# A change to a kernel

A Trainium2 kernel in raw Bass. Each change is traced through the code before it is run; then its result is given, and at the end why.

## The inputs

From the reference program:

~~~python
kernel_name = 'mk_conv_preact_d2_conv_nchw16_35c695'
~~~

The reference program's inputs, by name, type and shape:

~~~text
x: float32 [8, 16, 512, 512]
L0_conv_w_fft_real: float32 [16, 16, 3, 3, 3]
L0_conv_w_fft_imag: float32 [16, 16, 3, 3, 3]
L0_conv_rot_w: float32 [3, 16]
L0_conv_rot_b: float32 [3]
L0_conv_bn_gamma: float32 [3]
L0_conv_bn_beta: float32 [3]
L1_conv_weight: float32 [16, 16, 3, 3]
~~~

## The kernel

This version passes the check below. Parts that the changes do not touch are left out, as marked.

~~~python
from contextlib import ExitStack
import concourse.bass as bass
from concourse import mybir
F32 = mybir.dt.float32
F16 = mybir.dt.float16
BF16 = mybir.dt.bfloat16
ALU = mybir.AluOpType
ACT = mybir.ActivationFunctionType
AX = mybir.AxisListType
B, C, H, W = 8, 16, 512, 512
P = 128
NPIX = H * W
GROUP = 2
K3 = 27
PITCH = W // 2 + 1
TROWS = H // 4 + 1
FOUT = TROWS * PITCH
FIN = (TROWS + 1) * PITCH + 1
BANK = 512
CB = 2
CH = CB * BANK
NFULL = FOUT // CH
NCH = NFULL + 1
TAIL = FOUT - NFULL * CH
TWIN = FIN - NFULL * CH
ROWS_CH = 4
NS = 6
RING = NS * CH
NP = 3
STEPS = 2 * NCH
THIRD = NCH // NP
AHEAD = 6
LAG = 5
HEAD = 5
SUM_LAG = 7
PRIMED = 8
LEAD = 8
GN_EPS, BN_EPS = 1e-5, 1e-5
YS = 16.0
WS = 64.0
QS = 1.0 / (2 * YS) ** 2
PXP = NPIX // P
ACHUNK = 2048
NACH = PXP * C // ACHUNK
ASLOTS = 8
AROUND = 4
ABLK = ACHUNK // P
AS = 2.0 ** -8
_COLS = [("mask_g", 128), ("fold", 16), ("gm", 128), ("rep", 128), ("pair", 16), ("id16", 16),
         ("ones", 128), ("id0", 256), ("id1", 256), ("pmask", 2), ("row0", 1), ("rown", 1),
         ("u", 9), ("v", 9), ("cm", 4), ("sm", 3)]
COL = {}
# ... lines 53 to 56 left out
NCONST = _at
def conv_program(nc, x_pix, x_tiles, wf, rotw, small, w1band, consts, out):
    ctx = ExitStack()
    with ctx:
        def sb(name, shape, dt=F32):
            return ctx.enter_context(nc.sbuf_tensor(name, shape, dt))
        def sem(name):
            return ctx.enter_context(nc.semaphore(name))
        img = sb("img", [P, LEAD + FIN + 1])
        nat = sb("nat", [P, 2, RING + 2], F16)
        shf = sb("shf", [P, NS, 2, CH + 2], F16)
        wc = sb("wc", [P, 2, 2, 2, 2, 64], F16)
        cst = sb("cst", [P, NCONST])
        w32 = sb("w32", [P, 256])
        w132 = sb("w132", [P, 256])
        wtmp = sb("wtmp", [P, 256])
        stats = sb("stats", [P, (CB * NFULL + 1) * 6])
        gnp = sb("gnp", [P, 4, B])
        cur = sb("cur", [P, 2, 4])
        sm = sb("sm", [P, 32])
        smallp = sb("smallp", [P, 9])
        rw = sb("rw", [C, 3])
        wfs = sb("wfs", [2 * K3, 256])
        zc = sb("zc", [P, 320])
        zt = sb("zt", [2 * K3, 9 * B])
        zu = sb("zu", [2 * K3, 9 * B])
        tapsb = sb("tapsb", [9 * B, 256])
        zero = sb("zero", [P, 16], F16)
        zerof = sb("zerof", [P, PITCH])
        eps = sb("eps", [P, 1])
        ps = ctx.enter_context(nc.psum_tensor("ps", [P, 8, 512], F32))
        ahi = nat.rearrange("p f n -> p (f n)")[:, 0:AROUND * ABLK * (P + 2)].rearrange(
            "p (s k c) -> p s k c", s=AROUND, k=ABLK)
        alo = shf.rearrange("p q f n -> p (q f n)")[:, 0:AROUND * ACHUNK].bitcast(BF16).rearrange(
            "p (s k c) -> p s k c", s=AROUND, k=ABLK)
        taps = nc.dram_tensor("taps_scratch", [B, C, 5, 5, C], F32).ap()
        o = LEAD + AHEAD * CH
        apix = img[:, o:o + ASLOTS * ACHUNK].rearrange("p (s n) -> p s n", s=ASLOTS)
        o += ASLOTS * ACHUNK
        gmask = img[:, o:o + B * P].rearrange("p (b q) -> p b q", b=B)
        o += B * P
# ... lines 98 to 106 left out
        def c(name, parts=P):
            a, z = COL[name]
            return cst[0:parts, a:z]
# ... lines 110 to 123 left out
        x_in = [sem(f"x_in{s}") for s in range(NS)]
        w_in = sem("w_in")
        cur_ready = sem("cur_ready")
        y_act = sem("y_act")
        img_wrapped = sem("img_wrapped")
        sums_done = sem("sums_done")
        upper_done = sem("upper_done")
        y_ready = sem("y_ready")
        hi_ready = sem("hi_ready")
        lo_ready = sem("lo_ready")
        shf_in = [sem(f"shf_in{s}") for s in range(NS)]
        w_ready = sem("w_ready")
        pe_done = sem("pe_done")
        evac_done = sem("evac_done")
        st_in = sem("st_in")
        st_pe = sem("st_pe")
        st_var = sem("st_var")
        st_std = sem("st_std")
        out_done = [sem(f"out_done{s}") for s in range(NP)]
        y_raw = sem("y_raw")
        lo_part = sem("lo_part")
# ... lines 145 to 147 left out
        passed = sem("passed")
        def hold(eng, signal, value):
            eng.wait_ge(signal, value)
            eng.sem_inc(passed, 1)
        block = ctx.enter_context(nc.Block())
        def taps_out(eng, b, signal):
            for row in range(3):
                eng.dma_start(taps[b, :, 1 + row, 1:4, :].rearrange("c q o -> q c o"),
                              tapsb[9 * b + 3 * row:9 * b + 3 * row + 3, :].rearrange("q (c o) -> q c o", c=C)
                              ).then_inc(signal, 16)
        def step(b, layer, i, r):
            return b * STEPS + layer * NCH + i * NS + r
        def ring(layer, r):
            return (layer * NCH + r) % NS
        def rounds(b, layer, i, r):
            return b * (STEPS // NS) + i + (layer * NCH + r) // NS
        def shf_count(b, layer, i, r):
            s = ring(layer, r)
            both, lower = [(n + (s == NS - 1)) * 16 for n in (2, 1)]
            used0, used1 = len(range(s, NCH, NS)), len(range((s - NCH) % NS, NCH, NS))
            first = lower if s < HEAD else both
            layer0 = first + both * (used0 - 1)
            before = b * (layer0 + lower * used1)
            k = i + r // NS
            return before + (first + both * k if layer == 0 else layer0 + lower * (k + 1))
        def upper_count(b, layer, i, r):
            return b * (HEAD + NCH) + layer * HEAD + i * NS + r + 1
        def x_count(b, i, r):
            return 16 * (b * (6 if r % NS < 3 else 5) + i + r // NS + 1)
        def by_act(r):
            return r % 3 == 2
        def width_of(n):
            return TAIL if n == NFULL else CH
        def image_after(b):
            return nc.s_assert_within(b + 1, 1, B - 1, skip_runtime_bounds_check_because="b < B - 1 here")
        def image_before(b):
            return nc.s_assert_within(b - 1, 0, B - 1, skip_runtime_bounds_check_because="b > 0 here")
        @block.sync
        def _(sp):
            for dst, src in ((cst[:, :], consts), (rw[:, :], rotw), (smallp[:, :], small),
                             (wfs[:, :], wf), (w132[:, :], w1band)):
                sp.dma_start(dst, src).then_inc(const_in, 16)
            with sp.Fori(0, B) as b:
                with sp.Fori(0, NACH // ASLOTS) as jj:
# ... lines 192 to 203 left out
            def load_weights(b, parts):
                for half in range(2):
                    for r in range(2):
                        if 2 * half + r not in parts:
                            continue
                        for ci in range(2):
                            g = ((half * 2 + r) * 2 + ci) * C
                            for rows, m in (((r, 4), 0),) if half == 0 else (((2 + r, 2), 0), ((r, 2), 128)):
                                sp.dma_start(w32[g:g + C, m:m + 64 * rows[1]].rearrange("c (a m) -> c a m", m=64),
                                             taps[b, :, rows[0]:rows[0] + rows[1], ci:ci + 4, :].rearrange(
                                                 "c a q o -> c a (q o)")).then_inc(w_in, 16)
            taps_out(sp, 0, zdma)
            hold(sp, zdma, 16 * 4)
            load_weights(0, range(4))
            def load_x(b, i, r, width=CH):
                hold(sp, out_done[r % NP], 16 * (b * THIRD + i * 2 + r // NP + 1))
                n = i * NS + r
                sp.dma_start(img[:, bass.ds(LEAD + n * CH, width)], x_tiles[b, :, bass.ds(n * CH, width)]
                             ).then_inc(x_in[r % NS], 16)
            def make_shifted(b, layer, i, r, last=False):
                s = ring(layer, r)
                base, width = s * CH, (TAIL if last else CH) + 1
                hold(sp, lo_ready, step(b, layer, i, r) + (1 if last else 2))
                if layer == 0 and not (type(i) is int and i == 0 and r < HEAD):
                    sp.dma_start(shf[64:128, s, :, 0:width], nat[64:128, :, base:base + width]).then_inc(shf_in[s], 16)
                cuts = [0, width] if s < NS - 1 else [0, min(CH - PITCH, width // 2 if last else CH), width]
                for a, z in zip(cuts[:-1], cuts[1:]):
                    src = (base + PITCH + a) % RING
                    sp.dma_start(shf[0:64, s, :, a:z], nat[0:64, :, src:src + z - a]).then_inc(shf_in[s], 16)
            def store(b, i, r, width=CH):
                hold(sp, evac_done, step(b, 1, i, r) + 1 + PRIMED)
                hold(sp, out_done[r % NP], 16 * (b * THIRD + i * 2 + r // NP + THIRD))
                n = i * NS + r
                sp.dma_start(out[b, :, bass.ds(n * CH, width)], img[:, bass.ds(LEAD + n * CH, width)]
                             ).then_inc(out_done[r % NP], 16)
            def store_late(b, k):
                n = NCH - LAG + k
                store(b, 0, n, width_of(n))
            with sp.Fori(0, B) as b:
                for n in range(NS):
                    make_shifted(b, 0, 0, n)
                    if n < LAG:
                        with sp.If(b > 0):
                            store_late(image_before(b), n)
                    load_x(b, 0, n + AHEAD)
                with sp.Fori(1, 4) as i:
                    for r in range(NS):
                        load_x(b, i, r + AHEAD)
                        make_shifted(b, 0, i, r)
                for n in range(24, NCH):
                    if n + AHEAD < NCH:
                        load_x(b, 0, n + AHEAD, CH if n + AHEAD < NFULL else TWIN)
                    make_shifted(b, 0, 0, n, last=(n == NFULL))
                for n in range(NS):
                    make_shifted(b, 1, 0, n)
                    if n < 4:
                        with sp.If(b < B - 1):
                            if n == 0:
                                hold(sp, w_ready, 2 * b + 2)
                                hold(sp, taps_rest, 16 * 3 * (B - 1))
                            load_weights(image_after(b), (n,))
                    if n >= LAG:
                        store(b, 0, n - LAG)
                with sp.Fori(1, 3) as i:
                    for r in range(NS):
                        make_shifted(b, 1, i, r)
                        if r >= LAG:
                            store(b, i, r - LAG)
                        else:
                            store(b, i - 1, r + NS - LAG)
                for n in range(18, NCH):
                    make_shifted(b, 1, 0, n, last=(n == NFULL))
                    store(b, 0, n - LAG)
                    if n % 2 == 0 and n < 18 + 2 * AHEAD:
                        with sp.If(b < B - 1):
                            load_x(image_after(b), 0, (n - 18) // 2)
            for k in range(LAG):
                store_late(B - 1, k)
            for r in range(NP):
                sp.wait_ge(out_done[r], 16 * (B + 1) * THIRD)
        @block.tensor
        def _(pe):
            pe.sem_inc(pe_done, NS)
            pe.sem_inc(a_gram, AROUND)
            pe.wait_ge(a_zero, 1)
            with pe.Fori(0, B // 2) as bb:
                for h in range(2):
                    b = bb * 2 + h
                    accs = [ps[:, 2 * part + h, 0:P + 1] for part in range(2)]
                    pe.wait_ge(a_mask, b + 1)
                    for acc in accs:
                        nc.tensor.matmul(acc, zerof[:, 0:P], zerof[:, 0:P + 1], start=True, stop=False)
                    with pe.Fori(0, NACH // ASLOTS) as jj:
                        for s in range(ASLOTS):
                            pe.wait_ge(a_lo, b * NACH + jj * ASLOTS + s + 1 + ASLOTS)
                            for q in range(ABLK):
                                rhs = ahi[:, s % AROUND, q, 0:P + 1]
# ... lines 301 to 305 left out
                    mm.then_inc(zpe, 1)
            def mm(out_, lhs, rhs, last=True):
                m = nc.tensor.matmul(out_, lhs, rhs, start=True, stop=True)
                if last:
                    m.then_inc(zpe, 1)
            pe.wait_ge(const_in, 16 * 5)
            pe.wait_ge(zve, Z_SUMS)
            for h in range(2):
                mm(ps[0:C, 2 + h, 0:512], c("fold"), gmask[:, 4 * h:4 * h + 4, :].rearrange("p b q -> p (b q)"), False)
            mm(ps[0:C, 4, 0:B], c("fold"), colsum)
            pe.wait_ge(zve, Z_MOM)
            mm(ps[0:C, 4, 16:32], c("pair", C), zc[0:C, 0:16])
            pe.wait_ge(zve, Z_WA)
            for b in range(B):
                mm(ps[0:C, 4, 64 + 3 * b:67 + 3 * b], gram[:, b, :], zc[0:C, 72 + 3 * b:75 + 3 * b], b == B - 1)
            pe.wait_ge(zve, Z_FORMS)
            mm(ps[:, 5, 0:72], c("ones", C), zc[0:C, 96:168], False)
            mm(ps[:, 5, 128:152], c("rep", C), zc[0:C, 40:64])
            pe.wait_ge(zve, Z_T)
            mm(ps[0:9 * B, 6, 0:256], zt[:, :], wfs[:, :])
            def chunk(b, layer, i, r, width=CH, last=False):
                t = step(b, layer, i, r)
                s = ring(layer, r)
                pe.wait_ge(lo_ready, t + (1 if last else 2))
                pe.wait_ge(evac_done, t + 1 - NP + PRIMED)
                pe.wait_ge(shf_in[s], shf_count(b, layer, i, r))
                if layer == 1 or (type(i) is int and i == 0 and r < HEAD):
                    pe.wait_ge(upper_done, upper_count(b, layer, i, r))
                for q in range((width + BANK - 1) // BANK):
                    w = min(BANK, width - q * BANK)
                    k = 0
                    for whl, xhl in ((0, 0), (1, 0), (0, 1)):
                        for dj in range(2):
                            for kind in range(2):
                                at_ = q * BANK + dj
                                tiles = shf[:, s, xhl, at_:at_ + w] if kind else \
                                    nat[:, xhl, s * CH + at_:s * CH + at_ + w]
                                done = nc.tensor.matmul(
                                    ps[64 * kind:64 * kind + 64, CB * (s % NP) + q, 0:w],
                                    wc[:, layer, whl, kind, dj, :], tiles, start=(k == 0), stop=(k == 5))
                            k += 1
                done.then_inc(pe_done, 1)
            with pe.Fori(0, B) as b:
                for layer in range(2):
                    if layer == 1:
                        pe.wait_ge(st_in, b + 1)
                        nc.tensor.matmul(ps[:, 6, 0:2], c("gm"), sm[:, 2:4], start=True, stop=True).then_inc(st_pe, 1)
                    hold(pe, w_ready, 2 * b + layer + 2)
                    for r in range(NS):
                        chunk(b, layer, 0, r)
                    with pe.Fori(1, 5) as i:
                        for r in range(NS):
                            chunk(b, layer, i, r)
                    for n in range(30, NCH):
                        chunk(b, layer, 0, n, width_of(n), last=(n == NFULL))
        @block.scalar
        def _(act):
            act.sem_inc(evac_done, PRIMED)
            with act.Fori(0, B) as b:
                with act.Fori(0, NACH // ASLOTS) as jj:
                    for s in range(ASLOTS):
                        act.wait_ge(a_in[s], 16 * (b * (NACH // ASLOTS) + jj + 1))
                        act.wait_ge(a_gram, b * NACH + jj * ASLOTS + s + 1)
                        nc.scalar.activation(ahi[:, s % AROUND, :, 0:P], apix[:, s, :].rearrange("p (k c) -> p k c", c=P),
                                             ACT.Identity, scale=AS).then_inc(a_hi, 1)
            act.wait_ge(zve, Z_VAR)
            nc.scalar.activation(zc[0:C, 64:72], zc[0:C, 32:40], ACT.Sqrt).then_inc(zac, 1)
            act.wait_ge(zve, Z_BNVAR)
            nc.scalar.activation(zc[:, 176:179], zc[:, 172:175], ACT.Sqrt).then_inc(zac, 1)
            act.wait_ge(zve, Z_ANGLE)
            nc.scalar.activation(zc[:, 232:240], zc[:, 224:232], ACT.Tanh).then_inc(zac, 1)
            act.wait_ge(zve, Z_COSARG)
            nc.scalar.activation(zc[:, 248:256], zc[:, 240:248], ACT.Sin).then_inc(zac, 1)
            act.wait_ge(zve, Z_PHASE)
            nc.scalar.activation(zc[:, 272:288], zc[:, 256:272], ACT.Sin).then_inc(zac, 1)
            def y0(b, i, r, width=CH):
                if by_act(r):
                    if type(i) is int and i == 0 and r == 2:
                        act.wait_ge(cur_ready, b + 1)
                    hold(act, x_in[r % NS], x_count(b, i, r))
                    chunk = img[:, bass.ds(LEAD + (i * NS + r) * CH, width)]
                    nc.scalar.activation(chunk, chunk, ACT.Identity, bias=cur[:, 0, 3:4], scale=cur[:, 0, 1:2]
                                         ).then_inc(y_act, 1)
            def round_hi(b, layer, i, r, width=CH):
                t = step(b, layer, i, r)
                s = ring(layer, r)
                act.wait_ge(y_ready, t + 1)
                hold(act, pe_done, t + 1)
                nc.scalar.activation(nat[:, 0, s * CH:s * CH + width],
                                     img[:, bass.ds(LEAD + (i * NS + r) * CH, width)], ACT.Identity
                                     ).then_inc(hi_ready, 1)
            def evacuate(b, layer, i, r, width=CH):
                hold(act, pe_done, step(b, layer, i, r) + 1 + NS)
                at_ = CB * (ring(layer, r) % NP)
                banks = ps[:, at_:at_ + CB, :].rearrange("p a b -> p (a b)")
                nc.scalar.activation(img[:, bass.ds(LEAD + (i * NS + r) * CH, width)], banks[:, 0:width],
                                     ACT.Identity, bias=cur[:, layer, 0:1], scale=1.0 / (YS * WS)
                                     ).then_inc(evac_done, 1)
            with act.Fori(0, B) as b:
                for layer in range(2):
                    for n in range(NS):
                        if layer == 0 and n == 0:
                            y0(b, 0, 2)
                        round_hi(b, layer, 0, n)
                        if n >= LAG:
                            evacuate(b, layer, 0, n - LAG)
                        elif layer == 0:
                            with act.If(b > 0):
                                evacuate(image_before(b), 1, 0, NCH - LAG + n, width_of(NCH - LAG + n))
                        if layer == 0 and n > 0:
                            y0(b, 0, n + 2)
                    with act.Fori(1, 5) as i:
                        for r in range(NS):
                            round_hi(b, layer, i, r)
                            if r >= LAG:
                                evacuate(b, layer, i, r - LAG)
                            else:
                                evacuate(b, layer, i - 1, r + NS - LAG)
                            if layer == 0:
                                y0(b, i, r + 2)
                    for n in range(30, NCH):
                        round_hi(b, layer, 0, n, TWIN if n == NFULL else CH)
                        evacuate(b, layer, 0, n - LAG)
                        if layer == 0 and n + 2 < NCH:
                            y0(b, 0, n + 2, TWIN if n + 2 == NFULL else CH)
                    if layer == 0:
                        for n in range(NCH - LAG, NCH):
                            evacuate(b, 0, 0, n, width_of(n))
                        act.wait_ge(st_var, b + 1)
                        nc.scalar.activation(sm[:, 8:9], sm[:, 6:7], ACT.Sqrt, bias=eps[:, 0:1], scale=-QS
                                             ).then_inc(st_std, 1)
            for n in range(NCH - LAG, NCH):
                evacuate(B - 1, 1, 0, n, width_of(n))
        @block.gpsimd
        def _(pool):
            G = nc.gpsimd
            img_rows = img[:, LEAD:LEAD + TROWS * PITCH].rearrange("p (r s) -> p r s", s=PITCH)
            early = (NFULL - 1) * CH // PITCH
            def wrap(b, k, a, z):
                G.tensor_tensor(z, a, z, ALU.add).then_inc(pool_step, 1)
                hold(pool, pool_step, 6 * b + 2 * k + 1)
                return G.tensor_copy(a, z)
            pool.wait_ge(zve, Z_TAPS)
            pool.wait_ge(zdma, 16)
            for b in range(1, B):
                taps_out(pool, b, taps_rest)
            with pool.Fori(0, B) as b:
                for k, (lo, hi) in enumerate(((0, early), (early, TROWS))):
                    pool.wait_ge(sums_done, 2 * b + k + 1)
                    wrap(b, k, img_rows[:, lo:hi, 0], img_rows[:, lo:hi, PITCH - 1]).then_inc(pool_step, 1)
                pool.wait_ge(pool_step, 6 * b + 4)
                wrap(b, 2, img_rows[:, 0, :], img_rows[:, TROWS - 1, :]).then_inc(pool_step, 1)
                pool.wait_ge(pool_step, 6 * b + 6)
                pool.sem_inc(img_wrapped, 1)
        @block.vector
        def _(ve):
            V = nc.vector
# ... lines 463 to 473 left out
            with ve.Fori(0, B // 2) as bb:
                for h in range(2):
                    b = bb * 2 + h
                    with ve.Fori(0, NACH // ASLOTS) as jj:
                        for s in range(ASLOTS):
                            ve.wait_ge(a_hi, b * NACH + jj * ASLOTS + s + 1)
                            V.scalar_tensor_tensor(alo[:, s % AROUND, :, :], apix[:, s, :].rearrange("p (k c) -> p k c", c=P),
                                                   AS, ahi[:, s % AROUND, :, 0:P], ALU.mult, ALU.subtract).then_inc(a_lo, 1)
                    ve.wait_ge(zpe, b + 1)
                    V.tensor_copy(gtmp, ps[:, h, 0:P]).then_inc(a_part, 1)
                    V.tensor_copy(gcol[:, 0:1], ps[:, h, P:P + 1]).then_inc(a_part, 1)
                    ve.wait_ge(a_part, 3 * b + 2)
                    V.scalar_tensor_tensor(gtmp, ps[:, 2 + h, 0:P], 2.0, gtmp, ALU.mult, ALU.add).then_inc(a_part, 1)
                    V.tensor_tensor(colsum[:, bass.ds(b, 1)], ps[:, 2 + h, P:P + 1], gcol[:, 0:1], ALU.add)
                    hold(ve, a_part, 3 * b + 3)
# ... lines 489 to 491 left out
            def link(ins):
                count[0] += 1
                ins.then_inc(zve, 1)
                ve.wait_ge(zve, count[0])
                return count[0]
            pe_steps = [B]
            act_steps = [0]
            def after_pe():
                pe_steps[0] += 1
                ve.wait_ge(zpe, pe_steps[0])
            def after_act():
                act_steps[0] += 1
                ve.wait_ge(zac, act_steps[0])
            def at(k, n):
                assert k == n, (k, n)
# ... lines 507 to 527 left out
            def newton(inv, std, var, tmp):
                link(V.reciprocal(inv, std))
                link(V.tensor_tensor(tmp, inv, inv, ALU.mult))
                link(V.tensor_tensor(tmp, tmp, var, ALU.mult))
                link(V.tensor_scalar(tmp, tmp, -0.5, 1.5, ALU.mult, ALU.add))
                link(V.tensor_tensor(inv, inv, tmp, ALU.mult))
# ... lines 534 to 555 left out
            def bo(a):
                return a.rearrange("p (b o) -> p b o", o=3)
            def ob(a):
                return a.rearrange("p (b o) -> p o b", o=3)
# ... lines 560 to 611 left out
            def by_image(a):
                return a.unsqueeze(2).to_broadcast([n2, B, 9])
            def by_tap(a):
                return a.unsqueeze(1).to_broadcast([n2, B, 9])
# ... lines 616 to 622 left out
            PER_IMAGE = 3 + 1 + 2 + 3 + 1 + 3
            mark = [0]
            def chain(ins, b):
                mark[0] += 1
                ins.then_inc(dve_step, 1)
                ve.wait_ge(dve_step, b * PER_IMAGE + mark[0] + 3)
            def weights(b, layer, w):
                chain(V.scalar_tensor_tensor(wtmp[:, :], c("id0" if layer == 0 else "id1"), cur[:, layer, 2:3], w,
                                             ALU.mult, ALU.add), b)
                for kind in range(2):
                    src = wtmp[:, 128 * kind:128 * kind + 128].rearrange("p (a d m) -> p a d m", a=2, d=2)
                    hi, lo = [wc[:, layer, part, kind].rearrange("p d (a m) -> p a d m", a=2) for part in range(2)]
                    chain(V.tensor_copy(hi, src), b)
                    ins = V.tensor_tensor(lo, src, hi, ALU.subtract)
                ins.then_inc(w_ready, 1)
            def normalize(dst, src, layer):
                return V.tensor_scalar(dst, src, cur[:, layer, 0:1], cur[:, layer, 1:2], ALU.subtract, ALU.mult)
            def split_lo(b, layer, i, r, width=CH):
                s = ring(layer, r)
                ve.wait_ge(hi_ready, step(b, layer, i, r) + 1)
                lo = V.tensor_tensor(nat[:, 1, s * CH:s * CH + width],
                                     img[:, bass.ds(LEAD + (i * NS + r) * CH, width)],
                                     nat[:, 0, s * CH:s * CH + width], ALU.subtract)
                if s == 0:
                    lo.then_inc(lo_part, 1)
                    ve.wait_ge(lo_part, rounds(b, layer, i, r) + 1)
                    V.tensor_copy(nat[:, :, RING:RING + 1], nat[:, :, 0:1]).then_inc(lo_ready, 1)
                else:
                    lo.then_inc(lo_ready, 1)
            def y0(b, i, r, width=CH):
                if by_act(r):
                    return
                ve.wait_ge(x_in[r % NS], x_count(b, i, r))
                chunk = img[:, bass.ds(LEAD + (i * NS + r) * CH, width)]
                normalize(chunk, chunk, 0).then_inc(y_raw, 1)
            def zero_edge(b, i, r, last=False):
                n = i * NS + r
                rows = 3 if last else ROWS_CH
                if by_act(r):
                    ve.wait_ge(y_act, b * THIRD + i * 2 + r // 3 + 1)
                else:
                    ve.wait_ge(y_raw, 2 * (b * THIRD + i * 2 + r // 3) + r % 3 + 1)
                if type(n) is int and n == 0:
                    V.tensor_copy(img[:, LEAD + 1:LEAD + PITCH], zerof[:, 1:PITCH])
                if last:
                    V.tensor_copy(img[:, LEAD + FOUT + 1:LEAD + FOUT + PITCH], zerof[:, 1:PITCH])
                edge = img[:, bass.ds(LEAD + n * (ROWS_CH * PITCH), (rows - 1) * PITCH + 1)]
                V.tensor_copy(edge[:, 0:(rows - 1) * PITCH + 1:PITCH], zero[:, 0:rows]).then_inc(y_ready, 1)
            def mask_row(b, first):
                at_ = LEAD + (0 if first else FOUT - PITCH)
                V.tensor_scalar(img[:, at_:at_ + PITCH], img[:, at_:at_ + PITCH],
                                c("row0" if first else "rown"), None, ALU.mult).then_inc(row_done, 1)
                hold(ve, row_done, 2 * b + (1 if first else 2))
            def mask_columns(b, i, r, last=False):
                ve.wait_ge(evac_done, step(b, 0, i, r) + 1 + PRIMED)
                if last:
                    mask_row(b, False)
                rows = 2 if last else ROWS_CH
                pairs = img[:, bass.ds(LEAD - 1 + (i * NS + r) * (ROWS_CH * PITCH), rows * PITCH)].rearrange(
                    "p (k s) -> p k s", s=PITCH)[:, :, 0:2]
                V.tensor_tensor(pairs, pairs, c("pmask").unsqueeze(1).to_broadcast([P, rows, 2]),
                                ALU.mult).then_inc(col_done, 1)
            def sum_x1(b, i, r, width=CH):
                n = i * NS + r
                ve.wait_ge(col_done, b * NCH + n + 1)
                for k in range((width + BANK - 1) // BANK):
                    w = min(BANK, width - BANK * k)
                    ins = V.bn_stats(stats[:, bass.ds((n * CB + k) * 6, 6)],
                                     img[:, bass.ds(LEAD + n * CH + BANK * k, w)])
                return ins
            def y1(b, i, r, width=CH):
                chunk = img[:, bass.ds(LEAD + (i * NS + r) * CH, width)]
                normalize(chunk, chunk, 1).then_inc(y_ready, 1)
            def copy_upper(b, layer, i, r, width=CH, last=False):
                s = ring(layer, r)
                ve.wait_ge(lo_ready, step(b, layer, i, r) + (1 if last else 2))
                V.tensor_copy(shf[64:128, s, :, 0:width + 1], nat[64:128, :, s * CH:s * CH + width + 1]
                              ).then_inc(upper_done, 1)
            def step0(b, i, r, last=False):
                mask_columns(b, i, r - SUM_LAG)
                y0(b, i, r, TWIN if last else CH)
                sum_x1(b, i, r - SUM_LAG)
                zero_edge(b, i, r, last)
                split_lo(b, 0, i, r - 1)
            with ve.Fori(0, B) as b:
# ... lines 708 to 710 left out
                ve.wait_ge(cur_ready, b + 1)
                for n in range(SUM_LAG):
                    y0(b, 0, n)
                    if n > 0:
                        split_lo(b, 0, 0, n - 1)
                    zero_edge(b, 0, n)
                    if n >= 2:
                        copy_upper(b, 0, 0, n - 2)
                    if n == 1:
                        ve.wait_ge(w_in, 16 * 12 * (b + 1))
                        weights(b, 0, w32[:, :])
                ve.wait_ge(evac_done, step(b, 0, 0, 0) + 1 + PRIMED)
                mask_row(b, True)
                with ve.Fori(0, 4) as i:
                    for r in range(SUM_LAG, SUM_LAG + NS):
                        step0(b, i, r)
                step0(b, 0, 31)
                step0(b, 0, 32, last=True)
                split_lo(b, 0, 0, NFULL, TWIN)
                for n in range(NCH - SUM_LAG, NFULL - 1):
# ... lines 731 to 735 left out
                mask_columns(b, 0, NFULL, last=True)
                sum_x1(b, 0, NFULL, TAIL).then_inc(sums_done, 1)
                hold(ve, sums_done, 2 * b + 2)
                chain(V.bn_aggr(sm[:, 2:4], stats[:, :]), b)
# ... lines 740 to 743 left out
                chain(V.tensor_copy(mean, ps[:, 6, 0:1]), b)
                V.scalar_tensor_tensor(neg, mean, mean, ps[:, 6, 1:2], ALU.mult, ALU.subtract).then_inc(st_var, 1)
                ve.wait_ge(st_var, b + 1)
                chain(V.tensor_scalar(var, neg, -QS, GN_EPS * QS, ALU.mult, ALU.add), b)
# ... lines 748 to 753 left out
                y1(b, 0, 1)
                split_lo(b, 1, 0, 0)
                split_lo(b, 1, 0, 1)
                chain(V.tensor_scalar(cur[:, 1, 2:3], two_q, YS * WS, None, ALU.mult), b)
                weights(b, 1, w132[:, :])
                y1(b, 0, 2)
                copy_upper(b, 1, 0, 0)
                y1(b, 0, 3)
                per_image = mark[0]
                for n in range(2, NS):
                    split_lo(b, 1, 0, n)
                    y1(b, 0, n + 2)
                    copy_upper(b, 1, 0, n - 1)
                with ve.Fori(1, 5) as i:
                    for r in range(NS):
                        split_lo(b, 1, i, r)
                        y1(b, i, r + 2)
                        copy_upper(b, 1, i, r - 1)
                split_lo(b, 1, 0, 30)
                y1(b, 0, NFULL, TWIN)
                copy_upper(b, 1, 0, 29)
                for n in (31, 32):
                    split_lo(b, 1, 0, n, TWIN if n == NFULL else CH)
                    copy_upper(b, 1, 0, n - 1)
                copy_upper(b, 1, 0, NFULL, TAIL, last=True)
            assert per_image == PER_IMAGE, (per_image, PER_IMAGE)
Z_ZPAD = 1
Z_SUMS = 2
Z_MOM = Z_SUMS + 4 + 2
Z_VAR = Z_MOM + 4
Z_WA = Z_VAR + 5 + 3 + 3
Z_FORMS = Z_WA + 1 + 6 + 1
Z_BNVAR = Z_FORMS + 3 + 2 + 3 + 2 + 3 + 2 + 2
Z_ANGLE = Z_BNVAR + 5 + 1 + 3 + 1
Z_COSARG = Z_ANGLE + 1
Z_PHASE = Z_COSARG + 2
Z_T = Z_PHASE + 10 + 6 + 3
Z_TAPS = Z_T + 1
def row_first(band):
    import numpy as np
    return np.ascontiguousarray(band.reshape(P, 2, 2, 2, 32).transpose(0, 1, 3, 2, 4)).reshape(P, 256)
def constants():
    import numpy as np
    k = np.zeros((P, NCONST), np.float32)
    def put(name, a):
        lo, hi = COL[name]
        a = np.asarray(a, np.float32)
        k[0:a.shape[0], lo:hi] = a.reshape(a.shape[0], hi - lo)
# ... lines 802 to 811 left out
    half, r, ci = p // 64, p // 32 % 2, p // 16 % 2
    id0, id1 = np.zeros((P, 2, 2, 64)), np.zeros((P, 2, 2, 64))
    for kind in range(2):
        rows0 = 2 * (half if kind == 0 else 1 - half) + r
        rows1 = 2 * (half if kind == 0 else 1 - half) + 1 - r
        for dj in range(2):
# ... lines 818 to 834 left out
    put("cm", np.tile(np.abs(fs)[:, None] == np.arange(4), (2, 1)))
    put("sm", np.tile((np.abs(fs)[:, None] == np.arange(1, 4)) * np.sign(fs)[:, None], (2, 1)))
# ... lines 837 to 842 left out
    rows = np.zeros((B, 4, 2, C, TROWS + 1, PITCH), np.float32)
# ... lines 844 to 850 left out
    for half in range(2):
# ... lines 852 to 864 left out
def kernel(x, L0_conv_w_fft_real, L0_conv_w_fft_imag, L0_conv_rot_w, L0_conv_rot_b, L0_conv_bn_gamma,
# ... lines 866 to 872 left out
    args = [nc.dram_tensor(name, a.shape, F32, kind="ExternalInput").ap() for name, a in arrays.items()]
    out = nc.dram_tensor("out", (B, P, FOUT), F32, kind="ExternalOutput").ap()
# ... lines 875 to 879 left out
~~~

## The check

Each version is built for the chip and then run in the instruction-level simulator with its race detector on. The run must end, and the outputs must be finite and agree with the reference within bounds. A version can fail by a data race, a semaphore race, a deadlock, NaN or inf, wrong values, a read of memory that it has not written, or a refusal by the build. The simulator fills memory that was never written with NaN and refuses most reads of bytes that still belong to an earlier tile.

## Change 1, to the kernel above

~~~diff
--- before.py
+++ after.py
@@ -24,9 +24,12 @@
 TAIL = FOUT - NFULL * CH
 TWIN = FIN - NFULL * CH
 ROWS_CH = 4
+PASSES = [(whl, xhl, dj) for whl, xhl in ((0, 0), (1, 0), (0, 1)) for dj in range(2)]
 NS = 6
 RING = NS * CH
 NP = 3
+NXT = PITCH + 3
+TRAIL = 2
 STEPS = 2 * NCH
 THIRD = NCH // NP
 AHEAD = 6
@@ -63,8 +66,8 @@
         def sem(name):
             return ctx.enter_context(nc.semaphore(name))
         img = sb("img", [P, LEAD + FIN + 1])
-        nat = sb("nat", [P, 2, RING + 2], F16)
-        shf = sb("shf", [P, NS, 2, CH + 2], F16)
+        nat = sb("nat", [P, 2, RING + NXT], F16)
+        alo = sb("alo", [P, AROUND, ABLK, P], BF16)
         wc = sb("wc", [P, 2, 2, 2, 2, 64], F16)
         cst = sb("cst", [P, NCONST])
         w32 = sb("w32", [P, 256])
@@ -86,8 +89,6 @@
         eps = sb("eps", [P, 1])
         ps = ctx.enter_context(nc.psum_tensor("ps", [P, 8, 512], F32))
         ahi = nat.rearrange("p f n -> p (f n)")[:, 0:AROUND * ABLK * (P + 2)].rearrange(
-            "p (s k c) -> p s k c", s=AROUND, k=ABLK)
-        alo = shf.rearrange("p q f n -> p (q f n)")[:, 0:AROUND * ACHUNK].bitcast(BF16).rearrange(
             "p (s k c) -> p s k c", s=AROUND, k=ABLK)
         taps = nc.dram_tensor("taps_scratch", [B, C, 5, 5, C], F32).ap()
         o = LEAD + AHEAD * CH
@@ -127,13 +128,12 @@
         y_act = sem("y_act")
         img_wrapped = sem("img_wrapped")
         sums_done = sem("sums_done")
-        upper_done = sem("upper_done")
         y_ready = sem("y_ready")
         hi_ready = sem("hi_ready")
         lo_ready = sem("lo_ready")
-        shf_in = [sem(f"shf_in{s}") for s in range(NS)]
         w_ready = sem("w_ready")
         pe_done = sem("pe_done")
+        lower_done = sem("lower_done")
         evac_done = sem("evac_done")
         st_in = sem("st_in")
         st_pe = sem("st_pe")
@@ -161,19 +161,10 @@
             return (layer * NCH + r) % NS
         def rounds(b, layer, i, r):
             return b * (STEPS // NS) + i + (layer * NCH + r) // NS
-        def shf_count(b, layer, i, r):
-            s = ring(layer, r)
-            both, lower = [(n + (s == NS - 1)) * 16 for n in (2, 1)]
-            used0, used1 = len(range(s, NCH, NS)), len(range((s - NCH) % NS, NCH, NS))
-            first = lower if s < HEAD else both
-            layer0 = first + both * (used0 - 1)
-            before = b * (layer0 + lower * used1)
-            k = i + r // NS
-            return before + (first + both * k if layer == 0 else layer0 + lower * (k + 1))
-        def upper_count(b, layer, i, r):
-            return b * (HEAD + NCH) + layer * HEAD + i * NS + r + 1
         def x_count(b, i, r):
             return 16 * (b * (6 if r % NS < 3 else 5) + i + r // NS + 1)
+        def bank_of(n):
+            return CB * (n % 4)
         def by_act(r):
             return r % 3 == 2
         def width_of(n):
@@ -216,20 +207,12 @@
             hold(sp, zdma, 16 * 4)
             load_weights(0, range(4))
             def load_x(b, i, r, width=CH):
+                if r >= AHEAD:
+                    hold(sp, lo_ready, step(b, 0, i, r - AHEAD) + 1)
                 hold(sp, out_done[r % NP], 16 * (b * THIRD + i * 2 + r // NP + 1))
                 n = i * NS + r
                 sp.dma_start(img[:, bass.ds(LEAD + n * CH, width)], x_tiles[b, :, bass.ds(n * CH, width)]
                              ).then_inc(x_in[r % NS], 16)
-            def make_shifted(b, layer, i, r, last=False):
-                s = ring(layer, r)
-                base, width = s * CH, (TAIL if last else CH) + 1
-                hold(sp, lo_ready, step(b, layer, i, r) + (1 if last else 2))
-                if layer == 0 and not (type(i) is int and i == 0 and r < HEAD):
-                    sp.dma_start(shf[64:128, s, :, 0:width], nat[64:128, :, base:base + width]).then_inc(shf_in[s], 16)
-                cuts = [0, width] if s < NS - 1 else [0, min(CH - PITCH, width // 2 if last else CH), width]
-                for a, z in zip(cuts[:-1], cuts[1:]):
-                    src = (base + PITCH + a) % RING
-                    sp.dma_start(shf[0:64, s, :, a:z], nat[0:64, :, src:src + z - a]).then_inc(shf_in[s], 16)
             def store(b, i, r, width=CH):
                 hold(sp, evac_done, step(b, 1, i, r) + 1 + PRIMED)
                 hold(sp, out_done[r % NP], 16 * (b * THIRD + i * 2 + r // NP + THIRD))
@@ -241,7 +224,6 @@
                 store(b, 0, n, width_of(n))
             with sp.Fori(0, B) as b:
                 for n in range(NS):
-                    make_shifted(b, 0, 0, n)
                     if n < LAG:
                         with sp.If(b > 0):
                             store_late(image_before(b), n)
@@ -249,13 +231,9 @@
                 with sp.Fori(1, 4) as i:
                     for r in range(NS):
                         load_x(b, i, r + AHEAD)
-                        make_shifted(b, 0, i, r)
-                for n in range(24, NCH):
-                    if n + AHEAD < NCH:
-                        load_x(b, 0, n + AHEAD, CH if n + AHEAD < NFULL else TWIN)
-                    make_shifted(b, 0, 0, n, last=(n == NFULL))
+                for n in range(24 + AHEAD, NCH):
+                    load_x(b, 0, n, CH if n < NFULL else TWIN)
                 for n in range(NS):
-                    make_shifted(b, 1, 0, n)
                     if n < 4:
                         with sp.If(b < B - 1):
                             if n == 0:
@@ -266,13 +244,11 @@
                         store(b, 0, n - LAG)
                 with sp.Fori(1, 3) as i:
                     for r in range(NS):
-                        make_shifted(b, 1, i, r)
                         if r >= LAG:
                             store(b, i, r - LAG)
                         else:
                             store(b, i - 1, r + NS - LAG)
                 for n in range(18, NCH):
-                    make_shifted(b, 1, 0, n, last=(n == NFULL))
                     store(b, 0, n - LAG)
                     if n % 2 == 0 and n < 18 + 2 * AHEAD:
                         with sp.If(b < B - 1):
@@ -323,41 +299,45 @@
             mm(ps[:, 5, 128:152], c("rep", C), zc[0:C, 40:64])
             pe.wait_ge(zve, Z_T)
             mm(ps[0:9 * B, 6, 0:256], zt[:, :], wfs[:, :])
-            def chunk(b, layer, i, r, width=CH, last=False):
-                t = step(b, layer, i, r)
-                s = ring(layer, r)
-                pe.wait_ge(lo_ready, t + (1 if last else 2))
-                pe.wait_ge(evac_done, t + 1 - NP + PRIMED)
-                pe.wait_ge(shf_in[s], shf_count(b, layer, i, r))
-                if layer == 1 or (type(i) is int and i == 0 and r < HEAD):
-                    pe.wait_ge(upper_done, upper_count(b, layer, i, r))
-                for q in range((width + BANK - 1) // BANK):
-                    w = min(BANK, width - q * BANK)
-                    k = 0
-                    for whl, xhl in ((0, 0), (1, 0), (0, 1)):
-                        for dj in range(2):
+            def quarter(b, layer, k, half, kind, n, q, first, last):
+                whl, xhl, dj = PASSES[k]
+                rows = slice(64 * half, 64 * half + 64)
+                w = min(BANK, width_of(n) - q * BANK)
+                at_ = ring(layer, n) * CH + q * BANK + dj + (PITCH if half != kind and kind else 0)
+                return nc.tensor.matmul(ps[64 * kind:64 * kind + 64, bank_of(n) + q, 0:w],
+                                        wc[rows, layer, whl, kind, dj, :], nat[rows, xhl, at_:at_ + w],
+                                        start=first, stop=last)
+            def layer_of(b, layer):
+                banks = [(n, q) for n in range(NCH) for q in range((width_of(n) + BANK - 1) // BANK)]
+                lowered = (b * 2 + layer) * len(banks)
+                for at_ in range(len(banks) + TRAIL):
+                    if at_ < len(banks):
+                        n, q = banks[at_]
+                        t = step(b, layer, 0, n)
+                        if q == 0:
+                            hold(pe, lo_ready, t + (1 if n == NFULL else 2))
+                            hold(pe, evac_done, t + PRIMED - (0 if n == 0 else 4 if n < 4 else 3))
+                    if at_ >= TRAIL:
+                        hold(pe, lower_done, lowered + at_ - TRAIL + 1)
+                    for k in range(len(PASSES)):
+                        if at_ < len(banks):
                             for kind in range(2):
-                                at_ = q * BANK + dj
-                                tiles = shf[:, s, xhl, at_:at_ + w] if kind else \
-                                    nat[:, xhl, s * CH + at_:s * CH + at_ + w]
-                                done = nc.tensor.matmul(
-                                    ps[64 * kind:64 * kind + 64, CB * (s % NP) + q, 0:w],
-                                    wc[:, layer, whl, kind, dj, :], tiles, start=(k == 0), stop=(k == 5))
-                            k += 1
-                done.then_inc(pe_done, 1)
+                                done = quarter(b, layer, k, 0, kind, n, q, k == 0, False)
+                            if k == len(PASSES) - 1:
+                                done.then_inc(lower_done, 1)
+                        if at_ >= TRAIL:
+                            m, p = banks[at_ - TRAIL]
+                            for kind in range(2):
+                                done = quarter(b, layer, k, 1, kind, m, p, False, k == len(PASSES) - 1)
+                            if k == len(PASSES) - 1 and (m, p + 1) not in banks:
+                                done.then_inc(pe_done, 1)
             with pe.Fori(0, B) as b:
                 for layer in range(2):
                     if layer == 1:
                         pe.wait_ge(st_in, b + 1)
                         nc.tensor.matmul(ps[:, 6, 0:2], c("gm"), sm[:, 2:4], start=True, stop=True).then_inc(st_pe, 1)
                     hold(pe, w_ready, 2 * b + layer + 2)
-                    for r in range(NS):
-                        chunk(b, layer, 0, r)
-                    with pe.Fori(1, 5) as i:
-                        for r in range(NS):
-                            chunk(b, layer, i, r)
-                    for n in range(30, NCH):
-                        chunk(b, layer, 0, n, width_of(n), last=(n == NFULL))
+                    layer_of(b, layer)
         @block.scalar
         def _(act):
             act.sem_inc(evac_done, PRIMED)
@@ -396,7 +376,7 @@
                                      ).then_inc(hi_ready, 1)
             def evacuate(b, layer, i, r, width=CH):
                 hold(act, pe_done, step(b, layer, i, r) + 1 + NS)
-                at_ = CB * (ring(layer, r) % NP)
+                at_ = bank_of(r)
                 banks = ps[:, at_:at_ + CB, :].rearrange("p a b -> p (a b)")
                 nc.scalar.activation(img[:, bass.ds(LEAD + (i * NS + r) * CH, width)], banks[:, 0:width],
                                      ACT.Identity, bias=cur[:, layer, 0:1], scale=1.0 / (YS * WS)
@@ -414,16 +394,7 @@
                                 evacuate(image_before(b), 1, 0, NCH - LAG + n, width_of(NCH - LAG + n))
                         if layer == 0 and n > 0:
                             y0(b, 0, n + 2)
-                    with act.Fori(1, 5) as i:
-                        for r in range(NS):
-                            round_hi(b, layer, i, r)
-                            if r >= LAG:
-                                evacuate(b, layer, i, r - LAG)
-                            else:
-                                evacuate(b, layer, i - 1, r + NS - LAG)
-                            if layer == 0:
-                                y0(b, i, r + 2)
-                    for n in range(30, NCH):
+                    for n in range(NS, NCH):
                         round_hi(b, layer, 0, n, TWIN if n == NFULL else CH)
                         evacuate(b, layer, 0, n - LAG)
                         if layer == 0 and n + 2 < NCH:
@@ -646,7 +617,7 @@
                 if s == 0:
                     lo.then_inc(lo_part, 1)
                     ve.wait_ge(lo_part, rounds(b, layer, i, r) + 1)
-                    V.tensor_copy(nat[:, :, RING:RING + 1], nat[:, :, 0:1]).then_inc(lo_ready, 1)
+                    V.tensor_copy(nat[:, :, RING:RING + NXT], nat[:, :, 0:NXT]).then_inc(lo_ready, 1)
                 else:
                     lo.then_inc(lo_ready, 1)
             def y0(b, i, r, width=CH):
@@ -693,11 +664,6 @@
             def y1(b, i, r, width=CH):
                 chunk = img[:, bass.ds(LEAD + (i * NS + r) * CH, width)]
                 normalize(chunk, chunk, 1).then_inc(y_ready, 1)
-            def copy_upper(b, layer, i, r, width=CH, last=False):
-                s = ring(layer, r)
-                ve.wait_ge(lo_ready, step(b, layer, i, r) + (1 if last else 2))
-                V.tensor_copy(shf[64:128, s, :, 0:width + 1], nat[64:128, :, s * CH:s * CH + width + 1]
-                              ).then_inc(upper_done, 1)
             def step0(b, i, r, last=False):
                 mask_columns(b, i, r - SUM_LAG)
                 y0(b, i, r, TWIN if last else CH)
@@ -714,8 +680,6 @@
                     if n > 0:
                         split_lo(b, 0, 0, n - 1)
                     zero_edge(b, 0, n)
-                    if n >= 2:
-                        copy_upper(b, 0, 0, n - 2)
                     if n == 1:
                         ve.wait_ge(w_in, 16 * 12 * (b + 1))
                         weights(b, 0, w32[:, :])
@@ -757,25 +721,19 @@
                 chain(V.tensor_scalar(cur[:, 1, 2:3], two_q, YS * WS, None, ALU.mult), b)
                 weights(b, 1, w132[:, :])
                 y1(b, 0, 2)
-                copy_upper(b, 1, 0, 0)
                 y1(b, 0, 3)
                 per_image = mark[0]
                 for n in range(2, NS):
                     split_lo(b, 1, 0, n)
                     y1(b, 0, n + 2)
-                    copy_upper(b, 1, 0, n - 1)
                 with ve.Fori(1, 5) as i:
                     for r in range(NS):
                         split_lo(b, 1, i, r)
                         y1(b, i, r + 2)
-                        copy_upper(b, 1, i, r - 1)
                 split_lo(b, 1, 0, 30)
                 y1(b, 0, NFULL, TWIN)
-                copy_upper(b, 1, 0, 29)
                 for n in (31, 32):
                     split_lo(b, 1, 0, n, TWIN if n == NFULL else CH)
-                    copy_upper(b, 1, 0, n - 1)
-                copy_upper(b, 1, 0, NFULL, TAIL, last=True)
             assert per_image == PER_IMAGE, (per_image, PER_IMAGE)
 Z_ZPAD = 1
 Z_SUMS = 2
~~~

### Trace

1. The hunks in order:
   - Constants: PASSES, NXT = 260 and TRAIL = 2 are added.
   - Buffers: `nat` grows from RING+2 to RING+260, `shf` goes, `alo` becomes a buffer of its own.
   - Semaphores: `upper_done` and `shf_in` go, `lower_done` comes.
   - Helpers: the `shf` counts go; `bank_of(n) = CB * (n % 4)` comes.
   - SP: `load_x` gains a `lo_ready` hold; `make_shifted` and its calls go.
   - PE: `chunk` becomes `quarter` and `layer_of`, unrolled, with K=64 row halves.
   - ACT: `evacuate` uses `bank_of(r)`; the inner loop is unrolled.
   - DVE: the ring tail copy goes from 1 to 260 columns; `copy_upper` goes.

2. Sizes. PITCH = 257, FOUT = 33153, NFULL = 32, NCH = 33, TAIL = 385, TWIN = 643, RING = 6144. `shf` took 24624 bytes per partition. `alo` takes 4*16*128*2 = 16384 and `nat` grows by 1032, so space shrinks. `ahi` needs 8320 of the 12808 flat elements. `alo` keeps the shape [P,4,16,128] that its writer uses. Lines 98-106, 301-305 and 463-473 are left out.

3. Are the operands the same numbers? Before, kind 0 read `nat` unshifted. Kind 1 read `shf`, whose rows 64:128 copied `nat` at the same place and rows 0:64 copied it at +PITCH. Now `(PITCH if half != kind and kind else 0)` gives 257 only for kind 1, half 0. The weight rows are `wc[rows, ...]`, the same partitions as before. K=128 is split into two K=64 halves summed in PSUM, so the sums agree.

4. Are the reads written first? The furthest column for a full chunk is s*1024 + 512 + 1 + 257 + 512, which is 258 columns into the next slot.
   - For s = 5 the end is 6402, inside 6404 and inside the 260 copied by `nat[:, :, RING:RING + NXT]`.
   - `lo_ready >= t + 2` means chunk t+1 is split, and for slot 0 the increment sits on the tail copy itself.
   - Chunk 32 reads to 385+1+257 = 643 = TWIN, the rounded width. It sits in slot 2 (layer 0) or slot 5 (layer 1), ending at 5763, and `lo_ready >= t + 1` suffices.

5. Is a slot overwritten while read? `round_hi` waits `pe_done >= t + 1`; with the prime of 6, step t-6 is finished. The slot's other reader is step t-7, which finishes earlier. The tail is rewritten by `split_lo` after `hi_ready` of t, and its reader was step t-7. `pe_done` is on the last upper matmul of the chunk. The chunk's lower matmuls are behind it through `hold(pe, lower_done, ...)`, and the skill's tensor page says matmuls complete in program order. Ordered.

6. PSUM row tiles. The Trainium skill's PSUM page warns that two TensorE writes from different row tiles into one bank and quadrant at once raise a collision or give wrong sums. Bank index 2n+q maps to bank (2n+q) % 8. At trip `at_` the lower half writes index `at_` and the upper half index `at_`-2.
   - Trip 0: lower bank 0 only. Trip 2: lower bank 2, upper bank 0, after `lower_done >= 1`. Trip 10: banks 2 and 0.
   - Trips 65 and 66: upper only, indices 63 and 64, waits up to lowered+65; 65 increments come per layer, and lowered = (2b+layer)*65.
   - A lower group and its upper group never overlap: the wait at the trip's start is for exactly that index.

7. Accumulation flags. `start` is true only at k = 0 of half 0, so `first_mm` clears the bank on the two quadrants of that kind. Half 1 starts with `start=False` on columns already written by half 0. No other group opens in that bank until evacuation. Kinds use separate quadrants. Holds.

8. Bank reuse against ScalarE. `evac_done` after step u is u+9. For n >= 4 the wait t+8-3 = t+5 gives step t-4, the previous user of the bank. For n = 0 the wait t+8 demands all earlier steps, covering n = 1..3 across the layer change. ACT calls `evacuate` with i = 0 everywhere now, so `bank_of(r)` sees the true n, including `NCH - LAG + n`.

9. Bank 6 is now also used by chunks with n % 4 == 3. The statistics matmul into `ps[:, 6, 0:2]` comes after `st_in`, which follows the DVE statistics of the whole layer. DVE's reads of it precede `weights(b, 1)`, and PE holds `w_ready` before chunk 0. At the start, the taps in bank 6 are consumed before weights exist. No collision.

10. Does the trailing half make a cycle? `pe_done` for chunk m now needs chunk m+1 started, so `split_lo(m+2)`.
    - ACT's `evacuate(n-5)` follows `round_hi(n)` and needs split n-3. DVE reaches it in `step0(n-2)`, whose only evacuation wait is for n-9.
    - PE chunk t waits for evacuation t-4, after `round_hi(t+1)`, which needs `pe_done` of t-5. At the start of chunk t, chunk t-2 is already complete.
    - Layer 0, b > 0, n = 0: ACT evacuates chunk 32 after `round_hi(b,0,4)`, which needs step 66b-2, finished by the drain trips. No cycle.

11. SP. `load_x` for chunk n+6 holds `lo_ready` of step n plus 1, so the earlier `x_in[n % 6]` wait has passed before the semaphore moves again. That ordering was given by `make_shifted(n-1)` for most loads. Load 6 now needs split 0 rather than split 1. DVE performs split 0 after `cur_ready`, beyond the setup that uses the `img` aliases seen. DVE's `y0(6)` needs only load 6, which needs split 0, done at DVE's n = 1. Loads cover 6-11, 12-29, 30-32. The next image's first six carry no new hold, but `store(b, 0, n - LAG)` has already waited on layer 1 evacuations, so their `x_in` waits are past.

12. Removed waits. Every wait on `shf_in` and `upper_done` was in `chunk`, which is gone, and the printed calls of `copy_upper` and `make_shifted` are all removed. Partition starts 0 and 64 with 64 rows and 64 output partitions match legal row and column tiles. Each output is at most 512 fp32, one bank.

13. ACT unrolling. n = 6..32 runs `round_hi`, `evacuate(n-5)`, `y0(n+2)` with TWIN at 32, the order of the old loop. PE's body is about 3120 matmuls per image; the Trainium skill does not give a bound that this breaks.

14. Weighing. Data, counts and banks all close. The riskiest new access is the upper half accumulating into a bank just written by the other row tile; `hold(pe, lower_done, lowered + at_ - TRAIL + 1)` closes it. What remains is the size of the unrolled bodies and the left-out lines. The forecast is that the version passes.

Verdict before the run: it passes the check (chance of passing: 82 in 100).

### Result

The version passed the check. It also gave the right result on a Trainium2 chip.

## Why change 1 passed

A near version failed with a semaphore race:

~~~text
SemaphoreRace: DVE (I-7241) waits for semaphore $121 x_in0 >= 32, which can be met by SP (I-257) (incremented it to 32) and also by SP (I-436) (incremented it to 64): on hardware the wait may pass after either.
~~~

From that version to this one:

~~~diff
--- before.py
+++ after.py
@@ -208,4 +208,6 @@
             load_weights(0, range(4))
             def load_x(b, i, r, width=CH):
+                if r >= AHEAD:
+                    hold(sp, lo_ready, step(b, 0, i, r - AHEAD) + 1)
                 hold(sp, out_done[r % NP], 16 * (b * THIRD + i * 2 + r // NP + 1))
                 n = i * NS + r
~~~

The near version broke at `load_x`. Load n adds 16 to `x_in[n % NS]`, while DVE or ACT waits on it for at least a count. In the passing kernel `make_shifted`, in program order on SP, held `lo_ready` before later loads; this change removes it.

The code's order now comes from `hold(sp, lo_ready, step(b, 0, i, r - AHEAD) + 1)`. Load 12 (i=1, r=6) needs `lo_ready >= 7`, that is split 6. DVE runs split 6 after its own `y0(b, 0, 6)`, whose `x_count` is 16*(0+0+1+1) = 32. For chunks ACT normalizes, the chain is `y_act`, `y_ready`, `hi_ready`, then the split.

The near version lacks exactly those two lines. Its message names this wait, `x_in0 >= 32`. SP I-257 (to 32) is likely load 6. I-436 (to 64, the fourth increment) is likely the looped load of chunk 18. The remaining `out_done` hold did not stop SP; image 0 has no earlier store, so its priming is in left-out lines. The message names an increment that the wait did not count; it races because it is ordered neither after the wait nor after the increments that the wait counted. The upper-half PSUM accumulation is separately ordered by the `lower_done` hold.

The trace in hindsight. Step 11 decided it: it names the new `lo_ready` hold, says "the earlier `x_in[n % 6]` wait has passed before the semaphore moves again", and ties it to the removed `make_shifted`. Step 14 ranked the upper-half accumulation as riskiest; no run shows that hold missing. Step 9 (tap values consumed before the weights) and step 11 (`img` aliases) rest partly on left-out lines. The result settles step 14's doubt about the unrolled bodies, in the check and on the chip by its own run.

To carry over. When a change removes DMA issues whose waits also paced later loads on that queue, check that each load incrementing a shared semaphore is still ordered after the consumer's previous wait on it, or after the increments that this wait counted.
